# A change to a kernel

A Trainium2 kernel in raw Bass. Each change is traced through the code before it is run; then its result is given, and at the end why.

## The inputs

From the reference program:

~~~python
kernel_name = 'mk_hybrid_d1_jaxref_r8_d1c295'
~~~

The reference program's inputs, by name, type and shape:

~~~text
L0_attn_a_x: float32 [16, 256, 128]
L0_attn_a_Wq: float32 [128, 128]
L0_attn_a_Wk: float32 [128, 128]
L0_attn_a_Wv: float32 [128, 128]
L0_attn_a_Wff: float32 [128, 128]
L0_attn_a_bff: float32 [128]
L0_attn_b_Wq: float32 [128, 128]
L0_attn_b_bq: float32 [128]
L0_attn_b_Wk: float32 [128, 128]
L0_attn_b_bk: float32 [128]
L0_attn_b_Wv: float32 [128, 128]
L0_attn_b_bv: float32 [128]
L0_attn_b_Wo: float32 [128, 128]
L0_attn_b_bo: float32 [128]
L0_attn_b_scale: float32 [1]
L0_ffn_wg: float32 [8, 128]
L0_ffn_bg: float32 [8]
L0_ffn_Wgate: float32 [8, 512, 128]
L0_ffn_Wup: float32 [8, 512, 128]
L0_ffn_Wdown: float32 [8, 128, 512]
~~~

## The kernel

This version passes the check below. Parts that the changes do not touch are left out, as marked.

~~~python
from contextlib import ExitStack
import numpy as np
import concourse.bass as bass
from concourse import mybir
F32 = mybir.dt.float32
F32R = mybir.dt.float32r
BF16 = mybir.dt.bfloat16
I32 = mybir.dt.int32
ACT = mybir.ActivationFunctionType
ALU = mybir.AluOpType
AX = mybir.AxisListType
B, S, D = 16, 256, 128
HEADS = 16
DH = D // HEADS
TOKENS = B * S
P = 128
TILES = TOKENS // P
QUAD = 4
GROUPS = HEADS // QUAD
HALVES = 2
H_TOKENS = TOKENS // HALVES
H_TILES = TILES // HALVES
STEPS = B * GROUPS // HALVES
ROUNDS = H_TILES // QUAD
ROW = 32
SHIFT_ROW = 3 * DH
EXPERTS = 8
# ... lines 28 to 39 left out
C_SIN = C_COS + S
C_KBIAS = C_SIN + S
# ... lines 42 to 47 left out
N_PERM = 4 * GROUPS * P
C_STAGED = C_PERM + N_PERM
def at_least(engine, semaphore, value):
    if not (isinstance(value, int) and value <= 0):
        engine.wait_ge(semaphore, value)
def pipelined(engine, body, first, n, steps, unroll):
    assert first % unroll == 0 and (n - first) % unroll == 0
    for t in range(first):
        body(t, t % unroll)
    with engine.Fori(0, (n - first) // unroll) as turn:
        for u in range(unroll):
            body(turn * unroll + (first + u), u)
    for t in range(n, steps):
        body(t, t % unroll)
class Hybrid:
    def __init__(self, nc, ctx, dram):
# ... lines 64 to 66 left out
        self.work = sb("work", [P, TILES, D])
# ... lines 68 to 81 left out
        self.stack = [sb(f"stack{i}", [P, 2 * S], F32R) for i in range(GROUPS)]
        self.q_shifted = [sb(f"q_shifted{i}", [P, S], F32R) for i in range(2)]
        self.row_max = [sb(f"row_max{i}", [P, 2, QUAD, ROW]) for i in range(2)]
        self.v_ones = [sb(f"v_ones{g}", [P, 2, QUAD, ROW]) for g in range(GROUPS)]
        self.out_t = [sb(f"out_t{i}", [P, S]) for i in range(2)]
        self.junk = self.sb("junk", [P, QUAD, P + S], BF16)
# ... lines 88 to 106 left out
        self.PS = ctx.enter_context(nc.psum_tensor("PS", [P, 8, 512], F32))
# ... lines 108 to 110 left out
        self.ident = self.consts[:, C_IDENT:C_IDENT + P]
# ... lines 112 to 122 left out
    def setup(self):
# ... lines 124 to 129 left out
        lower = self.work[:, :, :].rearrange("p t d -> p (t d)")
# ... lines 131 to 138 left out
        with nc.Block() as block:
            @block.sync
            def _(sp):
# ... lines 142 to 153 left out
                blank = self.row_max[0][:, :, :, :].rearrange("p q j r -> p (q j r)")
# ... lines 155 to 163 left out
            def _(act):
# ... lines 165 to 179 left out
                for i, (at, parts, _, cols) in enumerate(pieces):
                    act.wait_ge(raw[i], 16)
                    act.activation(parts[0][:, cols], at, ACT.Copy).then_inc(hi_ready, 1)
                act.wait_ge(small, n + 16)
            @block.gpsimd
            def _(pool):
                for i in range(2):
                    pool.memset(self.row_max[i][:, :, :, :], 0.0).then_inc(cleared, 1)
                for g in range(GROUPS):
                    pool.memset(self.v_ones[g][:, :, :, :], 0.0).then_inc(ones_set, 1)
                    pool.wait_ge(ones_set, g + 1)
                    pool.memset(self.v_ones[g][:, :, :, DH:DH + 1], 1.0)
# ... lines 192 to 196 left out
            def _(dve):
                for i, (at, parts, _, cols) in enumerate(pieces):
                    dve.wait_ge(hi_ready, i + 1)
                    dve.tensor_tensor(parts[1][:, cols], at, parts[0][:, cols].bitcast(F32), ALU.subtract)\
# ... lines 201 to 205 left out
                dve.tensor_copy(self.ident_b[:, :], self.ident)
# ... lines 207 to 211 left out
    def norm_stats(self, dve, i, u, s, base):
        self.carry_wait(dve)
        for j in range(QUAD):
            dve.bn_stats(self.stats[:, j, :], self.X[:, base + QUAD * i + j, :]).then_inc(s["stats_done"], 1)
# ... lines 216 to 223 left out
    def norm_rows(self, dve, i, u, s, xn, base):
# ... lines 225 to 236 left out
        for j in range(QUAD):
            dve.tensor_scalar(xn[:, j, :], self.X[:, base + QUAD * i + j, :], self.mean_var[u][:, j, 0:1],
                              self.rstd[u][:, j:j + 1], ALU.subtract, ALU.mult).then_inc(s["xn_done"], 1)
    def ring(self, at, n, *dims):
        out = []
        for i in range(2):
            v = self.scratch[:, at + i * n:at + (i + 1) * n]
# ... lines 244 to 247 left out
    def project(self, tag, half, rotary, pool_job=None):
        nc, PS = self.nc, self.PS
        base = half * H_TILES
# ... lines 251 to 257 left out
        part = [self.scratch[:, 3072 + 512 * i:3584 + 512 * i] for i in range(2)]
        kinds = ("q", "k", "qs", "ks") if rotary else ("q", "k")
        L = "b" if rotary else "a"
        T_BANK, V_BANK = 0, 7
        bank = {"q": 1, "k": 2, "qs": 3, "ks": 4}
        hi = {"q": self.q_hi, "k": self.k_hi}
        lo = {"q": self.q_lo, "k": self.k_lo}
        cols = lambda i: bass.ds(i * 512, 512)
        with nc.Block() as block:
# ... lines 267 to 269 left out
            def _(dve):
                def rotate(i):
                    for n, kind in enumerate(("q", "k")):
                        at_least(dve, rot_done, 6 * i + 3 * n)
                        for m, (src, trig) in enumerate(((kind, C_COS), (kind + "s", C_SIN))):
                            dve.wait_ge(proj_done, len(kinds) * i + kinds.index(src) + 1)
                            dve.scalar_tensor_tensor(
                                out=part[m].rearrange("p (b s) -> p b s", b=2),
                                in0=PS[:, bank[src], :].rearrange("p (b s) -> p b s", b=2),
                                scalar=self.bias[src][:, 0:1],
                                in1=self.consts[:, trig:trig + S].unsqueeze(1).to_broadcast((P, 2, S)),
                                op0=ALU.add, op1=ALU.mult).then_inc(rot_done, 1)
                        dve.wait_ge(rot_done, 6 * i + 3 * n + 2)
                        at_least(dve, qk_used, 2 * i + n - 1)
                        dve.tensor_tensor(turned[n], part[0], part[1], ALU.add)\
                           .then_inc(rot_done, 1)
                def low_parts(i):
                    for n, kind in enumerate(("q", "k")):
                        dve.wait_ge(hi_ready, 2 * i + n + 1)
                        value = turned[n] if rotary else PS[:, bank[kind], :]
                        scale = (self.bias["scale"][:, 0:1] if rotary else Q_SCALE_A) if kind == "q" else 1.0
                        dve.scalar_tensor_tensor(out=lo[kind][:, cols(i)], in0=value, scalar=scale,
                                                 in1=hi[kind][:, cols(i)].bitcast(F32), op0=ALU.mult,
                                                 op1=ALU.subtract).then_inc(qk_used, 1)
                def body(t, u):
                    if not (isinstance(t, int) and t >= ROUNDS):
                        self.norm_stats(dve, t, u, s, base)
                    if not (isinstance(t, int) and t < 1):
                        i = t - 1
                        if rotary:
                            rotate(i)
                        low_parts(i)
                        if rotary:
                            dve.wait_ge(v_done, i + 1)
                            dve.tensor_tensor(self.work[:, bass.ds(QUAD * i + base, QUAD), :],
                                              PS[:, V_BANK, :].rearrange("p (t d) -> p t d", t=QUAD),
                                              self.rows["b_v"][:, :].unsqueeze(1).to_broadcast((P, QUAD, D)),
                                              ALU.add).then_inc(v_used, 1)
                    if not (isinstance(t, int) and t >= ROUNDS):
                        self.norm_rows(dve, t, u, s, xn[u], base)
                pipelined(dve, body, 2, ROUNDS, ROUNDS + 1, 2)
            @block.tensor
            def _(pe):
                def body(i, u):
                    pe.wait_ge(s["xn_done"], QUAD * i + QUAD)
                    at_least(pe, xT_ready, i)
                    for j in range(QUAD):
                        mm = pe.transpose(PS[:, T_BANK, j * P:(j + 1) * P], xn[u][:, j, :], self.ident)
                    mm.then_inc(xT_done, 1)
                    pe.wait_ge(xT_ready, i + 1)
                    at_least(pe, qk_used, 2 * i)
                    for kind in kinds:
                        pe.matmul(PS[:, bank[kind], :], self.w_att[f"{L}_{kind}"][:, :], xT[u],
                                  start=True, stop=True).then_inc(proj_done, 1)
                    at_least(pe, v_used, i)
                    for j in range(QUAD):
                        mm = pe.matmul(PS[:, V_BANK, j * D:(j + 1) * D], xT[u][:, j * P:(j + 1) * P],
                                       self.w_att[f"{L}_v"][:, :], start=True, stop=True)
                    mm.then_inc(v_done, 1)
                pipelined(pe, body, 2, ROUNDS, ROUNDS, 2)
            @block.scalar
            def _(act):
                def body(t, u):
                    if not (isinstance(t, int) and t >= ROUNDS):
                        self.norm_root(act, t, u, s)
                    if not (isinstance(t, int) and t < 1):
                        i = t - 1
                        for n, kind in enumerate(("q", "k")):
                            if rotary:
                                act.wait_ge(rot_done, 6 * i + 3 * n + 3)
                            else:
                                act.wait_ge(proj_done, 2 * i + n + 1)
                            value = turned[n] if rotary else PS[:, bank[kind], :]
                            scale = (self.bias["scale"][:, 0:1] if rotary else Q_SCALE_A) if kind == "q" else 1.0
                            act.activation(hi[kind][:, cols(i)], value, ACT.Copy, scale=scale)\
                               .then_inc(hi_ready, 1)
                        if not rotary:
                            act.wait_ge(v_done, i + 1)
                            act.activation(self.work[:, bass.ds(QUAD * i + base, QUAD), :],
                                           PS[:, V_BANK, :].rearrange("p (t d) -> p t d", t=QUAD),
                                           ACT.Copy).then_inc(v_used, 1)
                    if not (isinstance(t, int) and t >= ROUNDS):
                        act.wait_ge(xT_done, t + 1)
                        act.activation(xT[u], PS[:, T_BANK, :], ACT.Copy).then_inc(xT_ready, 1)
                pipelined(act, body, 2, ROUNDS, ROUNDS + 1, 2)
    def attend(self, tag, half, causal):
        nc, PS = self.nc, self.PS
        base = half * H_TILES
        (stack_done, stack_ready, score_done, max_ready, shift_done, q_ready, scoreT_done, probs_ready,
         pv_done, outT_ready, out_done, rec_ready, out_used, v_ready) = (
            self.sem(f"{tag}_{n}") for n in
            ("stack_done", "stack_ready", "score_done", "max_ready", "shift_done", "q_ready",
             "scoreT_done", "probs_ready", "pv_done", "outT_ready", "out_done", "rec_ready",
             "out_used", "v_ready"))
# ... lines 364 to 381 stand in the diff
                            c = ((2 * n + m) * GROUPS + g) * P
                            mm = pe.matmul(PS[:, STACK_BANK, n * S:(n + 1) * S], self.perm[:, c:c + P],
                                           part[:, tokens], start=(m == 0), stop=(m == 1))
                    mm.then_inc(stack_done, 1)
                def scores(s, g, j):
                    at_least(pe, max_ready, per_head * (QUAD * s + j - 1))
                    out = PS[:, SCORE_BANK + j % 2, :]
                    r = slice(ROW * j, ROW * j + ROW)
                    for q in range(2):
                        mm = pe.matmul(out[:, q * S:(q + 1) * S], self.stack[g][r, q * P:(q + 1) * P],
# ... lines 392 to 397 stand in the diff
                        out = PS[:, KEYS_BANK + j, :]
                        r = slice(ROW * j, ROW * j + ROW)
                        for k in range(2):
                            at = (1 - k) * S
                            mm = pe.matmul(out[:, at:at + S], self.stack[g][r, S + k * P:S + (k + 1) * P],
                                           self.q_shifted[g % 2][r, :], start=(k == 0),
                                           stop=(k == 1 and not causal), skip_group_check=True)
                        if causal:
# ... lines 406 to 481 stand in the diff
                    dve.wait_ge(score_done, QUAD * s + j + 1)
                    out = PS[:, SCORE_BANK + j % 2, :]
                    to = self.row_max[g % 2]
                    if not causal:
                        dve.tensor_reduce(to[:, :, j, SHIFT_ROW:SHIFT_ROW + 1],
                                          out.rearrange("p (q k) -> p q k", q=2),
                                          AX.X, ALU.max).then_inc(max_ready, 1)
                        return
                    self.carry_wait(dve, j)
                    junk = self.junk[:, j, :]
                    dve.tensor_tensor_reduce(junk[:, 0:P], out[:, 0:P], self.q_mask[:, P:2 * P], 1.0, -BIG,
                                             ALU.add, ALU.max, to[:, 0, j, SHIFT_ROW:SHIFT_ROW + 1])\
                       .then_inc(max_ready, 1)
                    dve.tensor_tensor_reduce(junk[:, P:P + S], out[:, S:2 * S], self.q_mask, 1.0, -BIG, ALU.add,
# ... lines 496 to 526 stand in the diff
                    at_least(pool, pv_done, s - 3)
                    tiles = bass.ds((s - g) // 2 + base, 2)
                    pool.tensor_copy(self.v_ones[g][:, :, :, 0:DH],
                                     self.work[:, tiles, ROW * g:ROW * g + ROW]
                                     .rearrange("p q (j d) -> p q j d", j=QUAD)).then_inc(v_ready, 1)
                pipelined(pool, body, 4, STEPS, STEPS, 4)
    def finish(self, tag, half):
        nc, PS = self.nc, self.PS
        L = tag[0]
        base = half * H_TILES
        s = self.norm_sems(tag + "_f")
        (att_copied, aT_done, aT_ready, o_done, o_used, x_ready, xT_done, xT_ready, lg_done, lg_used,
         kept0, kept1) = (
            self.sem(f"{tag}_f_{n}") for n in
            ("att_copied", "aT_done", "aT_ready", "o_done", "o_used", "x_ready", "xT_done", "xT_ready",
             "lg_done", "lg_used", "kept0", "kept1"))
        kept = [kept0, kept1]
        att = self.ring(0, 512, QUAD)
        aT = self.ring(1024, 512)
        xn = self.ring(2048, 512, QUAD)
        xT = self.ring(3072, 512)
        AT_BANK, O_BANK, XT_BANK, LG_BANK = 0, 1, 3, 4
        def stages(t):
            if isinstance(t, int):
                return t < ROUNDS, t >= 1
            return True, True
        with nc.Block() as block:
            @block.gpsimd
            def _(pool):
                def body(i, u):
                    at_least(pool, aT_done, i - 1)
                    pool.tensor_copy(att[u], self.work[:, bass.ds(QUAD * i + base, QUAD), :])\
                        .then_inc(att_copied, 1)
                pipelined(pool, body, 2, ROUNDS, ROUNDS, 2)
            @block.tensor
            def _(pe):
                def body(t, u):
                    one, two = stages(t)
                    if one:
                        pe.wait_ge(att_copied, t + 1)
                        at_least(pe, aT_ready, t)
                        for j in range(QUAD):
                            mm = pe.transpose(PS[:, AT_BANK, j * P:(j + 1) * P], att[u][:, j, :], self.ident)
                        mm.then_inc(aT_done, 1)
                        pe.wait_ge(aT_ready, t + 1)
                        at_least(pe, o_used, t - 1)
                        for j in range(QUAD):
                            mm = pe.matmul(PS[:, O_BANK + u, j * D:(j + 1) * D], aT[u][:, j * P:(j + 1) * P],
                                           self.w_att[f"{L}_o"][:, :], start=True, stop=True)
                        mm.then_inc(o_done, 1)
                    if two:
                        i = t - 1
                        pe.wait_ge(s["xn_done"], QUAD * i + QUAD)
                        at_least(pe, xT_ready, i)
                        for j in range(QUAD):
                            mm = pe.transpose(PS[:, XT_BANK, j * P:(j + 1) * P], xn[1 - u][:, j, :], self.ident)
                        mm.then_inc(xT_done, 1)
                        pe.wait_ge(xT_ready, i + 1)
                        at_least(pe, lg_used, i)
                        for j in range(QUAD):
                            mm = pe.matmul(PS[:, LG_BANK, j * EXPERTS:(j + 1) * EXPERTS],
                                           xT[1 - u][:, j * P:(j + 1) * P], self.w_route[:, :],
                                           start=True, stop=True)
                        mm.then_inc(lg_done, 1)
                pipelined(pe, body, 2, ROUNDS, ROUNDS + 1, 2)
            @block.scalar
            def _(act):
                def body(t, u):
                    one, two = stages(t)
                    if one:
                        act.wait_ge(aT_done, t + 1)
                        act.activation(aT[u], PS[:, AT_BANK, :], ACT.Copy).then_inc(aT_ready, 1)
                    if two:
                        i = t - 1
                        act.wait_ge(xT_done, i + 1)
                        act.activation(xT[1 - u], PS[:, XT_BANK, :], ACT.Copy).then_inc(xT_ready, 1)
                    if one:
                        self.norm_root(act, t, u, s)
                pipelined(act, body, 2, ROUNDS, ROUNDS + 1, 2)
            @block.vector
            def _(dve):
                def body(t, u):
                    one, two = stages(t)
                    if one:
                        X4 = self.X[:, bass.ds(QUAD * t + base, QUAD), :]
# ... lines 612 to 618 left out
                        self.norm_stats(dve, t, u, s, base)
                    if two:
                        i = t - 1
                        dve.wait_ge(lg_done, i + 1)
                        dve.tensor_tensor(self.logits[:, bass.ds(QUAD * i + base, QUAD), :],
# ... lines 624 to 626 left out
                    if one:
                        at_least(dve, kept[u], 8 * (t - u) if not isinstance(t, int) else 16 * (t // 2))
                        self.norm_rows(dve, t, u, s, xn[u], base)
                pipelined(dve, body, 2, ROUNDS, ROUNDS + 1, 2)
            @block.sync
            def _(sp):
                def body(i, u):
                    sp.wait_ge(s["xn_done"], QUAD * i + QUAD)
                    sp.dma_start(self.work[:, bass.ds(QUAD * i + base, QUAD), :], xn[u]).then_inc(kept[u], 16)
                pipelined(sp, body, 2, ROUNDS, ROUNDS, 2)
                for k in kept:
                    sp.wait_ge(k, 16 * (ROUNDS // 2))
    def route(self, tag, half):
        nc, PS = self.nc, self.PS
        done, counted, exp_in, exp_out = (
            self.sem(f"{tag}_r_{n}") for n in ("done", "counted", "exp_in", "exp_out"))
        N = H_TILES * EXPERTS
# ... lines 644 to 646 left out
        at = 10 * N
        vec = [self.scratch[:, at + H_TILES * i:at + H_TILES * (i + 1)] for i in range(8)]
        m1, m2, mx, diff, ratio, one_plus, pos, _v = vec
        at += 8 * H_TILES
        eight = [self.scratch[:, at + EXPERTS * i:at + EXPERTS * (i + 1)] for i in range(8)]
        e_cnt, e_a, e_b, e_c, e_base, e_end, e_x, e_y = eight
        at += 8 * EXPERTS
        cmp = self.scratch[:, at:at + SLOT_TILES * EXPERTS].rearrange("p (i e) -> p i e", e=EXPERTS)
        at += SLOT_TILES * EXPERTS
        cnt = self.scratch[:, at:at + SLOT_TILES]
# ... lines 657 to 662 left out
        with nc.Block() as block:
            @block.vector
            def _(dve):
# ... lines 666 to 681 left out
                dve.tensor_tensor(diff, m2, m1, ALU.subtract).then_inc(exp_in, 1)
# ... lines 683 to 705 left out
                then(dve.tensor_tensor(e_base, cur, e_a, ALU.subtract))
                then(dve.tensor_tensor(place, src, total, ALU.subtract))
# ... lines 708 to 731 left out
            def _(act):
                act.wait_ge(exp_in, 1)
                act.activation(ratio, diff, ACT.Exp).then_inc(exp_out, 1)
    def scatter(self, tag, half):
        scattered = self.sem(f"{tag}_scattered")
        def job(pool):
            for t in range(half * H_TILES, (half + 1) * H_TILES):
                for slot in self.slot:
                    pool.indirect_dma_start(
                        self.x_slots[half], bass.IndirectOffsetOnAxis(ap=slot[:, t:t + 1], axis=0),
                        self.work[:, t, :], None).then_inc(scattered, 16)
            pool.wait_ge(scattered, 16 * 2 * H_TILES)
        return job
    def gather(self, tag, half, rows):
# ... lines 746 to 750 left out
        def job(pool):
            def fetch(n):
                at_least(pool, summed, 2 * (n - DEEP + 1))
                for k in range(2):
                    pool.indirect_dma_start(
                        y[n % DEEP][k], None, self.y_slots[half],
                        bass.IndirectOffsetOnAxis(ap=self.slot[k][:, first + n:first + n + 1], axis=0))\
# ... lines 758 to 760 left out
            for n in range(H_TILES):
# ... lines 762 to 768 left out
                for k in range(2):
                    pool.wait_ge(gated, 2 * n + k + 1)
                    at_least(pool, summed, 2 * n + k)
# ... lines 772 to 774 left out
    def experts(self, tag, half, pool_job):
        nc, PS = self.nc, self.PS
# ... lines 777 to 784 left out
        xT = [[self.stack[2 * i + k][:, 0:P] for k in range(2)] for i in range(2)]
# ... lines 786 to 790 left out
        XT_BANK, GATE_BANK, UP_BANK, HT_BANK, Y_BANK = 0, 1, 3, 5, 7
        N = SLOT_TILES
        LATE = 4
        slot_rows = lambda t: bass.ds(t * P, P)
        x_slots, y_slots = self.x_slots[half], self.y_slots[half]
        def stages(t):
            if isinstance(t, int):
                return t < N, 1 <= t <= N, t >= 2
            return True, True, True
        with nc.Block() as block:
            @block.sync
            def _(sp):
                def body(t, v):
                    if not (isinstance(t, int) and t >= N):
                        at_least(sp, xT_done, t - LOADS + 1)
                        sp.dma_start(xs[v], x_slots[slot_rows(t), :]).then_inc(loaded[v], 16)
                    if not (isinstance(t, int) and t < LATE):
# ... lines 808 to 811 left out
                pipelined(sp, body, LATE, N, N + LATE, LOADS)
# ... lines 813 to 817 left out
            def _(pe):
                cols = [None]
                def body(t, v):
                    one, two, three = stages(t)
                    u = v % 2
                    if v == 0:
                        _, cols[0] = nc.values_load_multi_w_load_instructions(
                            self.tile_cols[half][0:1, bass.ds(t, 5)], engines=[nc.tensor.engine],
# ... lines 826 to 828 left out
                    if one:
                        pe.wait_ge(loaded[v], 4 * (t - v) + 16)
                        at_least(pe, xT_ready, 2 * t)
                        pe.transpose(PS[:, XT_BANK, 0:P], xs[v], self.ident).then_inc(xT_done, 1)
                    if three:
                        i = t - 2
                        pe.wait_ge(h_ready, i + 1)
                        at_least(pe, hT_ready, i - 1)
                        for c in range(CHUNKS):
                            mm = pe.transpose(PS[:, HT_BANK + u, c * P:(c + 1) * P],
                                              hid[u][:, c * P:(c + 1) * P], self.ident)
                        mm.then_inc(hT_done, 1)
                    if two:
                        i = t - 1
                        pe.wait_ge(xT_ready, 2 * i + 2)
                        for w, bank, free, done in ((w_gate, GATE_BANK, silu_ready, gate_done),
                                                    (w_up, UP_BANK, h_ready, up_done)):
                            at_least(pe, free, i - 1)
                            for n, (a, b) in enumerate(((1, 0), (0, 1), (0, 0))):
                                mm = pe.matmul(PS[:, bank + 1 - u, :], xT[1 - u][a],
                                               w[b][:, bass.ds(e_new, HIDDEN)],
                                               start=(n == 0), stop=(n == 2))
                            mm.then_inc(done, 1)
                    if three:
                        pe.wait_ge(hT_ready, t - 1)
                        at_least(pe, y_ready, t - 2)
                        for c in range(CHUNKS):
                            mm = pe.matmul(PS[:, Y_BANK, 0:D], hT[u][:, c * P:(c + 1) * P],
                                           self.w_down[:, bass.ds(e_old + c * D, D)],
                                           start=(c == 0), stop=(c == CHUNKS - 1))
                        mm.then_inc(y_done, 1)
                pipelined(pe, body, 4, N, N + 2, 4)
            @block.scalar
            def _(act):
                def body(t, u):
                    one, two, three = stages(t)
                    if three:
                        i = t - 2
                        act.wait_ge(hT_done, i + 1)
                        act.activation(hT[u], PS[:, HT_BANK + u, :], ACT.Copy).then_inc(hT_ready, 1)
                    if two:
# ... lines 870 to 873 left out
                pipelined(act, body, 4, N, N + 2, 2)
            @block.vector
            def _(dve):
                def body(t, u):
                    one, two, three = stages(t)
                    if one:
# ... lines 880 to 882 left out
                        dve.tensor_tensor(xT[u][1], PS[:, XT_BANK, 0:P], xT[u][0].bitcast(F32),
                                          ALU.subtract).then_inc(xT_ready, 1)
                    if two:
# ... lines 886 to 890 left out
                    if three:
                        i = t - 2
                        at_least(dve, stored[u], 8 * (t - u) - 16 if not isinstance(t, int) else 16 * (i // 2))
                        dve.wait_ge(y_done, i + 1)
                        dve.tensor_copy(ys[u], PS[:, Y_BANK, 0:D]).then_inc(y_ready, 1)
                pipelined(dve, body, 4, N, N + 2, 2)
    def combine(self, tag, half):
# ... lines 898 to 900 left out
        half_done, x_done, out_done = (self.sem(f"{tag}_c_{n}") for n in ("half_done", "x_done", "out_done"))
        y = [[self.scratch[:, (2 * i + k) * D:(2 * i + k + 1) * D] for k in range(2)] for i in range(DEEP)]
        first = half * H_TILES
        with nc.Block() as block:
            @block.gpsimd
            def _(pool):
                for n in range(H_TILES):
                    t = first + n
                    at_least(pool, x_done, n - DEEP + 1)
                    for k in range(2):
                        pool.indirect_dma_start(
                            y[n % DEEP][k], None, self.y_slots[half],
                            bass.IndirectOffsetOnAxis(ap=self.slot[k][:, t:t + 1], axis=0))\
# ... lines 914 to 926 left out
            def _(sp):
                out = self.dram["out"].rearrange("(t p) d -> p t d", p=P)
                sp.dma_start(out[:, 0:first, :], self.X[:, 0:first, :]).then_inc(out_done, 16)
                for i in range(ROUNDS):
                    sp.wait_ge(x_done, QUAD * (i + 1))
                    t = slice(first + QUAD * i, first + QUAD * (i + 1))
                    sp.dma_start(out[:, t, :], self.X[:, t, :]).then_inc(out_done, 16)
                sp.wait_ge(out_done, 16 * (ROUNDS + 1))
# ... lines 935 to 952 left out
def constants():
# ... lines 954 to 958 left out
    angle = np.arange(S, dtype=np.float32)[None, :] * freqs[(p % DH) // 2][:, None]
    keep[:, C_COS:C_COS + S] = np.cos(angle)
    keep[:, C_SIN:C_SIN + S] = np.sin(angle) * np.where(p % 2 == 0, -1, 1)[:, None]
    keep[:, C_KBIAS] = p % ROW == SHIFT_ROW
# ... lines 963 to 968 left out
    for n, blocks in enumerate(((0, 1), (2,), (0, 2), (1,))):
        for g in range(GROUPS):
            for j in range(QUAD):
                for b in blocks:
                    for d in range(DH):
                        staged[DH * (QUAD * g + j) + d,
                               C_PERM + (n * GROUPS + g) * P + ROW * j + DH * b + d] = 1
    return keep, staged
def kernel(**inputs):
# ... lines 978 to 1007 left out
    return r.results[0]["out"].reshape(B, S, D)
~~~

## The check

Each version is built for the chip and then run in the instruction-level simulator with its race detector on. The run must end, and the outputs must be finite and agree with the reference within bounds. A version can fail by a data race, a semaphore race, a deadlock, NaN or inf, wrong values, a read of memory that it has not written, or a refusal by the build. The simulator fills memory that was never written with NaN and refuses most reads of bytes that still belong to an earlier tile. The race detector takes semaphore waits and drains, with what follows from them, as order. Queue order serves between TensorE's matmuls and transposes, except in the row-tile case below; on another engine it does not order a compute instruction's write after an earlier compute instruction's read, whatever the distance. It also counts as data races, when nothing orders them, two engines on one PSUM bank and 32-partition quadrant, reads included; two matmuls from different row tiles of one tiling mode into one bank and quadrant; and two Pool instructions in which different Q7 cores both read or both write the same 16 partitions, the cores being counted from each operand's start partition. A wait on an engine's compute instruction covers its earlier compute instructions. Most reads of SBUF or PSUM bytes last written under another tensor's name are refused, padding included.

## Change 1, to the kernel above

~~~diff
--- before.py
+++ after.py
@@ -364,18 +364,16 @@
         probs = [self.scratch[:, 2048 * i:2048 * (i + 1)].rearrange("p (j n) -> p j n", j=QUAD)
                  for i in range(2)]
         KEYS_BANK, SCORE_BANK, PV_BANK, STACK_BANK = 0, 4, 6, 7
-        SHIFT_BANK = SCORE_BANK + 1
         per_head = 2 if causal else 1
         left = P if causal else 0
-        def stages(t):
-            if isinstance(t, int):
-                return t < STEPS, 1 <= t <= STEPS, 2 <= t <= STEPS + 1, t >= 3
-            return True, True, True, True
+        def exists(t, late):
+            return not isinstance(t, int) or 0 <= t - late < STEPS
         with nc.Block() as block:
             @block.tensor
             def _(pe):
                 def stack_parts(t, g):
                     at_least(pe, stack_ready, 2 * t)
+                    at_least(pe, q_ready, t - 1)
                     tokens = bass.ds((t - g) * (S // GROUPS), S)
                     for n, parts in enumerate(((self.q_hi, self.q_lo), (self.k_hi, self.k_lo))):
                         for m, part in enumerate(parts):
@@ -392,6 +390,13 @@
                                        self.stack[g][r, S:2 * S], start=True, stop=True,
                                        skip_group_check=True)
                     mm.then_inc(score_done, 1)
+                def shifts(s, g):
+                    pe.wait_ge(max_ready, per_head * QUAD * (s + 1))
+                    for q in range(2):
+                        mm = pe.transpose(PS[:, STACK_BANK, q * P:(q + 1) * P],
+                                          self.row_max[g % 2][:, q, :, :].rearrange("p j r -> p (j r)"),
+                                          self.ident)
+                    mm.then_inc(shift_done, 1)
                 def scores_t(s, g, part):
                     at_least(pe, probs_ready, 2 * s + part - 1)
                     for j in (2 * part, 2 * part + 1):
@@ -406,76 +411,74 @@
                             mm = pe.matmul(out[:, P:3 * P], self.ident_b[:, :], self.key_mask[:, :],
                                            start=False, stop=True, skip_group_check=True)
                     mm.then_inc(scoreT_done, 1)
+                def products(s, g, k):
+                    skip = left if k == 1 else 0
+                    at = (1 - k) * S + skip
+                    for j in range(QUAD):
+                        mm = pe.matmul(PS[ROW * j:ROW * j + ROW, PV_BANK, skip:S],
+                                       self.v_ones[g][:, k, j, :], probs[g % 2][:, j, at:at + S - skip],
+                                       start=(k == 0), stop=(k == 1), skip_group_check=True)
+                    if k == 1:
+                        mm.then_inc(pv_done, 1)
                 def body(t, g):
-                    one, two, three, four = stages(t)
-                    if one:
-                        stack_parts(t, g)
-                    if three:
-                        pe.wait_ge(q_ready, t - 1)
-                        scores_t(t - 2, (g - 2) % GROUPS, 0)
-                    if two:
-                        at_least(pe, q_ready, t - 1)
-                        scores(t - 1, (g - 1) % GROUPS, 1)
-                        scores(t - 1, (g - 1) % GROUPS, 2)
-                    if three:
-                        scores_t(t - 2, (g - 2) % GROUPS, 1)
-                    if two:
-                        scores(t - 1, (g - 1) % GROUPS, 3)
-                    if four:
-                        s = t - 3
-                        pe.wait_ge(probs_ready, 2 * s + 2)
-                        pe.wait_ge(v_ready, s + 1)
-                        at_least(pe, out_used, s)
-                        for k in range(2):
-                            skip = left if k == 1 else 0
-                            at = (1 - k) * S + skip
-                            for j in range(QUAD):
-                                mm = pe.matmul(PS[ROW * j:ROW * j + ROW, PV_BANK, skip:S],
-                                               self.v_ones[(g - 3) % GROUPS][:, k, j, :],
-                                               probs[(g - 3) % 2][:, j, at:at + S - skip],
-                                               start=(k == 0), stop=(k == 1), skip_group_check=True)
-                        mm.then_inc(pv_done, 1)
-                    if one:
-                        pe.wait_ge(stack_ready, 2 * t + 2)
-                        scores(t, g, 0)
-                    if two:
-                        pe.wait_ge(max_ready, per_head * QUAD * t)
-                        for q in range(2):
-                            mm = pe.transpose(PS[:, SHIFT_BANK, q * P:(q + 1) * P],
-                                              self.row_max[(g - 1) % 2][:, q, :, :]
-                                              .rearrange("p j r -> p (j r)"), self.ident)
-                        mm.then_inc(shift_done, 1)
-                    if four:
-                        pe.wait_ge(outT_ready, s + 1)
+                    g1, g2, g3 = ((g - late) % GROUPS for late in (1, 2, 3))
+                    if exists(t, 1):
+                        pe.wait_ge(stack_ready, 2 * t)
+                        scores(t - 1, g1, 0)
+                    if exists(t, 3):
+                        pe.wait_ge(q_ready, t - 2)
+                        scores_t(t - 3, g3, 0)
+                    if exists(t, 2):
+                        shifts(t - 2, g2)
+                    if exists(t, 1):
+                        scores(t - 1, g1, 1)
+                    if exists(t, 3):
+                        scores_t(t - 3, g3, 1)
+                    if exists(t, 5):
+                        pe.wait_ge(outT_ready, t - 4)
+                        at_least(pe, out_used, t - 5)
                         for q in range(2):
                             mm = pe.transpose(PS[:, PV_BANK, S + q * P:S + (q + 1) * P],
-                                              self.out_t[(g - 3) % 2][:, q * P:(q + 1) * P], self.ident)
+                                              self.out_t[g1 % 2][:, q * P:(q + 1) * P], self.ident)
                         mm.then_inc(out_done, 1)
-                pipelined(pe, body, 4, STEPS, STEPS + 3, 4)
+                    if exists(t, 1):
+                        scores(t - 1, g1, 2)
+                    if exists(t, 0):
+                        stack_parts(t, g)
+                    if exists(t, 4):
+                        pe.wait_ge(probs_ready, 2 * (t - 3))
+                        pe.wait_ge(v_ready, t - 3)
+                        at_least(pe, outT_ready, t - 4)
+                        products(t - 4, g, 0)
+                    if exists(t, 1):
+                        scores(t - 1, g1, 3)
+                    if exists(t, 4):
+                        products(t - 4, g, 1)
+                pipelined(pe, body, 8, STEPS, STEPS + 5, 4)
             @block.scalar
             def _(act):
                 def body(t, g):
-                    one, two, three, four = stages(t)
-                    if one:
+                    if exists(t, 5):
+                        act.wait_ge(pv_done, t - 4)
+                        at_least(act, out_done, t - 6)
+                        act.activation(self.out_t[(g - 1) % 2][:, :], PS[:, PV_BANK, 0:S], ACT.Copy)\
+                           .then_inc(outT_ready, 1)
+                    if exists(t, 3):
+                        s = t - 3
+                        for part in range(2):
+                            act.wait_ge(scoreT_done, 2 * s + part + 1)
+                            at_least(act, pv_done, s - 1)
+                            act.activation(probs[(g - 3) % 2][:, 2 * part:2 * part + 2, left:2 * S],
+                                           PS[:, KEYS_BANK + 2 * part:KEYS_BANK + 2 * part + 2, left:2 * S],
+                                           ACT.Exp).then_inc(probs_ready, 1)
+                    if exists(t, 0):
                         act.wait_ge(stack_done, t + 1)
+                        at_least(act, scoreT_done, 2 * (t - 3))
                         act.activation(self.stack[g][:, 0:S], PS[:, STACK_BANK, 0:S], ACT.Copy)\
                            .then_inc(stack_ready, 1)
                         act.activation(self.stack[g][:, S:2 * S], PS[:, STACK_BANK, S:2 * S], ACT.Identity,
                                        bias=self.consts[:, C_KBIAS:C_KBIAS + 1]).then_inc(stack_ready, 1)
-                    if three:
-                        s = t - 2
-                        for part in range(2):
-                            act.wait_ge(scoreT_done, 2 * s + part + 1)
-                            at_least(act, pv_done, s - 1)
-                            act.activation(probs[g % 2][:, 2 * part:2 * part + 2, left:2 * S],
-                                           PS[:, KEYS_BANK + 2 * part:KEYS_BANK + 2 * part + 2, left:2 * S],
-                                           ACT.Exp).then_inc(probs_ready, 1)
-                    if four:
-                        s = t - 3
-                        act.wait_ge(pv_done, s + 1)
-                        act.activation(self.out_t[(g - 3) % 2][:, :], PS[:, PV_BANK, 0:S], ACT.Copy)\
-                           .then_inc(outT_ready, 1)
-                pipelined(act, body, 4, STEPS, STEPS + 3, 4)
+                pipelined(act, body, 8, STEPS, STEPS + 5, 4)
             @block.vector
             def _(dve):
                 def maxima(s, g, j):
@@ -496,31 +499,31 @@
                                              ALU.max, to[:, 1, j, SHIFT_ROW:SHIFT_ROW + 1])\
                        .then_inc(max_ready, 1)
                 def body(t, g):
-                    one, two, three, four = stages(t)
-                    if two:
-                        for j in range(1, QUAD):
-                            maxima(t - 1, (g - 1) % GROUPS, j)
-                    if one:
-                        maxima(t, g, 0)
-                    if two:
-                        dve.wait_ge(shift_done, t)
-                        dve.tensor_tensor(self.q_shifted[(g - 1) % 2][:, :],
-                                          self.stack[(g - 1) % GROUPS][:, 0:S].bitcast(F32),
-                                          PS[:, SHIFT_BANK, 0:S], ALU.subtract).then_inc(q_ready, 1)
-                    if four:
-                        s = t - 3
+                    g1, g2 = ((g - late) % GROUPS for late in (1, 2))
+                    if exists(t, 1):
+                        maxima(t - 1, g1, 0)
+                    if exists(t, 2):
+                        dve.wait_ge(shift_done, t - 1)
+                        dve.tensor_tensor(self.q_shifted[g % 2][:, :], self.stack[g2][:, 0:S].bitcast(F32),
+                                          PS[:, STACK_BANK, 0:S], ALU.subtract).then_inc(q_ready, 1)
+                    if exists(t, 1):
+                        maxima(t - 1, g1, 1)
+                    if exists(t, 5):
+                        s = t - 5
                         dve.wait_ge(out_done, s + 1)
                         rows = PS[:, PV_BANK, S:2 * S].rearrange("p (q j r) -> p q j r", q=2, j=QUAD)
                         dve.reciprocal(self.rec_den[:, :, :], rows[:, :, :, DH]).then_inc(rec_ready, 1)
                         dve.wait_ge(rec_ready, s + 1)
-                        gg = (g - 3) % GROUPS
-                        batch2 = (s - gg) // 2 if isinstance(s, int) else (t - (gg + 3)) // 2
-                        out = self.work[:, bass.ds(batch2 + base, 2), ROW * gg:ROW * gg + ROW]\
+                        batch2 = (s - g1) // 2 if isinstance(s, int) else (t - (g1 + 5)) // 2
+                        out = self.work[:, bass.ds(batch2 + base, 2), ROW * g1:ROW * g1 + ROW]\
                             .rearrange("p q (j d) -> p q j d", j=QUAD)
                         dve.tensor_tensor(out, rows[:, :, :, 0:DH],
                                           self.rec_den[:, :, :].unsqueeze(3).to_broadcast((P, 2, QUAD, DH)),
                                           ALU.mult).then_inc(out_used, 1)
-                pipelined(dve, body, 4, STEPS, STEPS + 3, 4)
+                    if exists(t, 1):
+                        maxima(t - 1, g1, 2)
+                        maxima(t - 1, g1, 3)
+                pipelined(dve, body, 8, STEPS, STEPS + 5, 4)
             @block.gpsimd
             def _(pool):
                 def body(s, g):
~~~

### Trace

1. Diff, in order.
 - `SHIFT_BANK` (bank 5) goes. `stages` becomes `exists(t, late)`.
 - `stack_parts` gains `at_least(pe, q_ready, t - 1)`.
 - New `shifts` transposes `row_max` into STACK_BANK (7).
 - New `products` is split by k over PV_BANK (6), columns 0:256.
 - PE body: scores lag 1, shifts 2, scores_t 3, products 4, out transposes 5. The out_used wait moves to the out transposes.
 - ACT body: out_t lags 5 with an out_done wait, Exp lags 3, and the stack copies gain a scoreT_done wait.
 - DVE body: maxima lag 1, q_shifted lags 2, normalise lags 5.
 - All three run `pipelined(..., 8, STEPS, STEPS + 5, 4)`.

2. Loop bounds. STEPS = 16*4/2 = 32. The assertion needs 8 % 4 = 0 and 24 % 4 = 0, and both hold. Trips 0 to 7 are Python integers, 8 to 31 are in the Fori, and 32 to 36 form the tail. The smallest symbolic values are t - 5 = 3 and t - 6 = 2, so making every stage exist in the loop is right. Indices: step t - 5 has group (g - 5) % 4 = g1 and parity (g - 1) % 2. Step t - 4 has group g. `(t - (g1 + 5)) // 2` at t = 8, g1 = 3 gives 0, as step 3 needs; at t = 9, g1 = 0 it gives 2, as step 4 needs.

3. Bank 7 now carries both the stacks and the shifts. Can a shift overwrite a stack that ACT is still reading? PE body t first waits `stack_ready, 2 * t`, which covers both copies of stack t - 1, and then issues `shifts(t - 2)`. At t = 33 there is no scores call, but body 32 already waited for 64. Can `stack_parts(t)` overwrite shifts that DVE still reads? It waits for q_ready t - 1, which covers q_shifted for step t - 2. At t = 2 that is q_ready 1, produced by DVE after shift_done 1, which PE increments earlier in the same body. Both directions are ordered, and no two engines meet in bank 7.

4. stack[g] is reused after four steps. ACT writes stack t over stack t - 4 after `stack_done, t + 1`. On PE, scores_t(t - 4) ran in body t - 1, before stack_parts(t), and the explicit scoreT_done 2(t - 3) covers it too. DVE's read of stack t - 4 for q_shifted is covered by PE's q_ready wait, and stack_done carries that to ACT.

5. row_max and q_shifted have two buffers each. maxima(t - 1) overwrites the buffer that shifts(t - 3) read; DVE body t - 1 waited for shift_done t - 2, which includes it. q_shifted for t - 2 overwrites what scores_t(t - 4) read in PE body t - 1; the wait for shift_done t - 1 covers that earlier PE work. scores_t(t - 3) waits for q_ready t - 2, its own value.

6. Score banks 4 and 5: score j waits for per_head*(4s + j - 1) maxima, and the last of those read the same bank two scores back. Key banks: part 0 waits for probs_ready 2s - 1 and part 1 for 2s, the previous readers of banks 0-1 and 2-3. These hold.

7. probs and v_ones: Exp for s = t - 3 waits for pv_done s - 1 = t - 4, covering products(t - 5), the last reader of that parity. Pool for step s waits for pv_done s - 3, covering step s - 4. The out_t write for t - 5 waits for out_done t - 6, covering the transposes of t - 7.

8. Bank 6 is used by PE (products in 0:S, transposes in S:2S), ACT (reads 0:S) and DVE (reads S:2S). Take t = 5. PE waits for outT_ready 1, transposes out_t of step 0 into S:2S and increments out_done to 1. DVE then waits `out_done, s + 1` = 1 and runs the reciprocal and the tensor_tensor on rows of bank 6; only the latter brings out_used to 1. Meanwhile PE issues scores(4, 2), stack_parts(5) and then `products(t - 4, g, 0)`, whose matmuls write bank 6 in all four quadrants. Does PE wait for out_used 1 between these?

9. Waits on that path at t = 5:
 - scores 2 asks for maxima up to j = 0 of step 4.
 - stack_parts asks for stack_ready 10 and q_ready 4; q_ready 4 comes from DVE body 5 before the normalise block.
 - products asks for probs_ready 4, v_ready 2 and outT_ready 1.
 
 Probs of step 1 come from ACT body 4. v_ready depends on pv_done alone. outT_ready 1 precedes the transposes. scores 3 asks for maxima j = 1, which DVE issues before normalising, so `products(..., 1)` is not covered either. The only out_used wait, `at_least(pe, out_used, t - 5)`, is 0 here.

10. A middle trip, t = 12: transposes for step 7 wait for out_used 7 (steps 0 to 6). DVE reads step 7's rows to reach out_used 8. products(8, .) wait for probs_ready 18, v_ready 9 and outT_ready 8, none of which follows out_used 8. PE asks for out_used 8 only at t = 13. At t = 35 the case is the same with steps 30 and 31; at t = 36 there are no products left. The removed placement `at_least(pe, out_used, s)` before the products used to provide this order.

11. Do disjoint columns excuse it? The Trainium skill's PSUM page says that a TensorE write and a VectorE read on one bank and quadrant collide even at disjoint columns of the bank. DVE reads all 128 partitions and the products write each 32-row strip, so all quadrants overlap. The check counts such a pair as a data race.

12. Remaining places. has_written in bank 6: between products k = 0 and k = 1 only scores 3 runs, in bank 5, so no start there clears the open groups. ACT's read of 0:S is ordered by outT_ready before both the transposes and the next products.

13. Cycles? PE body t needs outT_ready t - 4, which ACT gives at the top of its body t after pv_done t - 4 from PE body t - 1. DVE's out_done wait comes after maxima 0 and 1, which are enough for scores 2 and 3. ACT's stack t follows PE's stack_parts(t), which needs nothing later from ACT. No deadlock appears.

14. Weighing: buffer rotation and the new sharing of bank 7 are sound. Bank 6 lost the order between DVE's reads of the transposed output of step t - 5 and the PE matmuls of step t - 4, first at t = 5. The values would probably be right, since the columns are disjoint, but the missing order is present in every attend call. The forecast is a data race by PSUM bank conflict.

Verdict before the run: it fails with a data race (chance of passing: 4 in 100).

### Result

The version failed with a data race.

~~~text
PsumBankConflict: PSUM bank conflict (core 0): DVE READ(PS) and the earlier PE WRITE(PS) both use PSUM bank 6, partitions 0-31, and nothing orders them: the earlier instruction is PE instruction #145 and engine DVE is only synchronized with PE instructions through #138.
Prior Instruction I-559 :  PE Matmult wait:S[a0_s_outT_ready]>=1 out=[dt.float32@PS_set+3072:[[4096, 32], [1, 256]]] in=[dt.float32@scratch_set+2304:[[4096, 128], [1, 256]], dt.float32@v_ones1_set:[[256, 128], [1, 32]]] start_tensor_calc=True stop_tensor_calc=False tile_size=(128, 32) tile_position=(0, 0) 
Current Instruction I-1317 : DVE Reciprocal wait:S[a0_s_out_done]>=1 out=[dt.float32@rec_den_set:[[8, 128], [1, 8]]] in=[dt.float32@PS_set+3336:[[4096, 128], [32, 8]]]  update:S[a0_s_rec_ready]++1
~~~

## Trying a fix

Steps 8 and 9 found it: PE #145, I-559, is `products(1, 1, 0)` at t = 5, and I-1317 is the reciprocal of step 0; DVE is ordered only through PE #138. Before its products, PE must wait for out_used t - 4, which covers both k.

~~~diff
--- before.py
+++ after.py
@@ -449,4 +449,5 @@
                         pe.wait_ge(probs_ready, 2 * (t - 3))
                         pe.wait_ge(v_ready, t - 3)
+                        at_least(pe, out_used, t - 4)
                         at_least(pe, outT_ready, t - 4)
                         products(t - 4, g, 0)
~~~

The products of step t - 4 now follow DVE's last read of step t - 5; pv_done carries that order to ACT's next bank 6 read. The risk is a cycle: DVE reaches out_used t - 4 after maxima 0 and 1, shift_done t - 1 and out_done t - 4, all fed by earlier PE work in body t. At t = 4 the count is 0, and at t = 36 no products remain. A second fault in a left-out line is the remaining risk. Chance of passing: 92 in 100.

The patched version passed the check.

The run bears out the cause: with `at_least(pe, out_used, t - 4)` the conflict is gone, and the added wait closes no cycle. The patch cures the fault in the simulator; it was not run on a chip. It gives up the overlap of step t - 5's normalise with step t - 4's products. The transposes' `at_least(pe, out_used, t - 5)` now looks redundant, since body t - 1 already waited for that count.

## Why change 1 failed

By the check's text and the Trainium skill's PSUM page, a TensorE write and a VectorE read in one bank and quadrant need an order even at disjoint columns. Before the change, `at_least(pe, out_used, s)` stood before both bank 6 writers of step s, the products and then the transposes, so one wait protected both. The page reports PSUM_COLLISION and wrong data in colliding reads, so on a chip DVE's read could return wrong data if the two overlap in time (not run).

The trace in hindsight. Steps 8 and 9 decided it, and they hold when the waits at t = 5 are recounted. Step 12 leaves out a pair. In the failing version, from t = 6 on, ACT's read of 0:S for step t - 5 waits for pv_done t - 4 and out_done t - 6, and neither follows DVE's reads of the step t - 6 rows in the same bank. By the code this is a second unordered pair; no message showed it. The patched version covers it too: pv_done t - 4 now comes after PE's wait for out_used t - 5. The first result settles step 11 over disjoint columns. Step 13's view on deadlock was not settled by that run, which stopped at the conflict; the patched version, with one wait more, ran to its end. Step 14's "every attend call" follows from the printed bodies; the message shows one call only. Its reason for values that "would probably be right", disjoint columns, does not hold on a chip: by that page such accesses collide too, and colliding reads mostly return wrong data.

To carry over. When a software pipeline is re-staged and a release wait moves from one PSUM writer to another, recount for each access to that bank and quadrant whether a wait, its own or an earlier one that it follows, orders it after the other engines' latest accesses there, disjoint columns and pairs of reads included.
